# A change to a kernel

A Trainium2 kernel in Tile for eight cores. Each change is traced through the code before it is run; then its result is given, and at the end why.

## The inputs

From the reference program:

~~~python
kernel_name = 'mk_seq_preln_d1_jaxref_r4_2655cb'
~~~

The reference program's inputs, by name, type and shape, before any split over the cores:

~~~text
L0_attn_x: bfloat16 [8, 1024, 256]
L0_attn_W_dt: bfloat16 [256, 256]
L0_attn_b_dt: bfloat16 [256]
L0_attn_W_B: bfloat16 [8, 256]
L0_attn_W_C: bfloat16 [8, 256]
L0_attn_A_log: bfloat16 [256, 8]
L0_attn_D_param: bfloat16 [256]
L0_ffn_gate_w: bfloat16 [15, 256]
L0_ffn_fc1_w: bfloat16 [15, 512, 256]
L0_ffn_fc1_b: bfloat16 [15, 512]
L0_ffn_geglu_mult: bfloat16 [15, 256]
L0_ffn_fc2_w: bfloat16 [15, 256, 256]
L0_ffn_fc2_b: bfloat16 [15, 256]
L0_ffn_s_fc1_w: bfloat16 [1024, 256]
L0_ffn_s_fc1_b: bfloat16 [1024]
L0_ffn_s_geglu_mult: bfloat16 [512]
L0_ffn_s_fc2_w: bfloat16 [256, 512]
L0_ffn_s_fc2_b: bfloat16 [256]
~~~

## The kernel

This version passes the check below. Parts that the changes do not touch are left out, as marked.

~~~python
import concourse.tile as tile
from concourse import mybir
from concourse import bass
from concourse.masks import make_identity, make_upper_triangular
from contextlib import ExitStack
AF = mybir.ActivationFunctionType
OP = mybir.AluOpType
F32 = mybir.dt.float32
BF = mybir.dt.bfloat16
AX = mybir.AxisListType
L, D, N, E, F, FS = 1024, 256, 8, 15, 256, 512
NT = L // 128
CH = [(0, 256), (256, 256), (512, 256), (768, 128), (896, 128)]
LD = [(0, 256), (256, 256), (512, 256), (768, 256)]
GRP = [0, 0, 1]
UN = [(0, 2), (2, 2), (4, 3), (7, 1)]
CAP = [160, 128]
GTOK = [512, 384]
NCH = len(CH)
HMAX = 20.0
THR = 0.99 * HMAX * HMAX
def input_shard_spec():
    return {"L0_attn_x": (("core_a", "core_b", "hbm"), None, None)}
def kernel(tc, ins, outs):
    nc = tc.nc
    out = outs[0]
    ins = {k: (v[:, :, :] if len(v.shape) == 3 else v[:, :] if len(v.shape) == 2 else v[:]) for k, v in ins.items()}
    x = ins["L0_attn_x"]
    with ExitStack() as es:
        cp = es.enter_context(tc.sbuf_pool(name="const", bufs=1))
        sm = es.enter_context(tc.sbuf_pool(name="small", bufs=4))
        rt = es.enter_context(tc.sbuf_pool(name="route", bufs=2))
        ps = es.enter_context(tc.psum_pool(name="psmm", bufs=4))
        pa = es.enter_context(tc.psum_pool(name="psacc", bufs=1))
        p2 = es.enter_context(tc.psum_pool(name="pssm", bufs=2))
        dr = es.enter_context(tc.tile_pool(name="dram", bufs=1, space=bass.MemoryType.DRAM))
        pl_ = es.enter_context(tc.psum_pool(name="pstl", bufs=1))
        wks = ExitStack()
        wk = wks.enter_context(tc.sbuf_pool(name="wk", bufs=2))
        nc.scalar.preload_act_table_set("softplus")
        xs = cp.tile([128, NT, D], BF, name="xs")
# ... lines 42 to 44 left out
        wbc = cp.tile([32, D], BF, name="wbc")
        wdt = cp.tile([128, 2, D], BF, name="wdt")
        ve = cp.tile([4, 128], BF, name="ve")
        alog = cp.tile([128, 2, N], BF, name="alog")
        nc.scalar.dma_start(out=wdt[:], in_=ins["L0_attn_W_dt"].rearrange("(h p) d -> p h d", p=128))
        nc.scalar.dma_start(out=wbc[0:8, :], in_=ins["L0_attn_W_B"])
        nc.scalar.dma_start(out=wbc[8:16, :], in_=ins["L0_attn_W_C"])
        nc.scalar.dma_start(out=wbc[16:31, :], in_=ins["L0_ffn_gate_w"])
        nc.scalar.dma_start(out=ve[0:2, :], in_=ins["L0_attn_b_dt"].rearrange("(h p) -> h p", p=128))
        nc.scalar.dma_start(out=ve[2:4, :], in_=ins["L0_attn_D_param"].rearrange("(h p) -> h p", p=128))
        nc.scalar.dma_start(out=alog[:], in_=ins["L0_attn_A_log"].rearrange("(h p) n -> p h n", p=128))
        ident = cp.tile([128, 128], BF, name="ident")
        make_identity(nc, ident[:])
        tri = cp.tile([128, 128], BF, name="tri")
        make_upper_triangular(nc, tri[:], val=1.0, diag=False)
        ones = cp.tile([128, 128], BF, name="ones")
        nc.gpsimd.memset(ones[:], 1.0)
        mhalf = cp.tile([128, NT], F32, name="mhalf")
        nc.gpsimd.memset(mhalf[:], -0.5)
        c_, r_ = (0.1 + 0.001) / 2, (0.1 - 0.001) / 2
        kt = 0.5 / (r_ + 1e-8)
        cb = cp.tile([128, 1], F32, name="cb")
        nc.gpsimd.memset(cb[:], -c_ * kt)
        ioE = cp.tile([128, E], F32, name="ioE")
        for e in range(E):
            nc.gpsimd.memset(ioE[:, e:e + 1], float(e))
        fl = cp.tile([128, 12], F32, name="fl")
        nc.gpsimd.memset(fl[:], 0.0)
        fs = cp.tile([128, 5], F32, name="fs")
        fb = cp.tile([128, 16], BF, name="fb")
        nc.gpsimd.memset(fb[:], 0.0)
        fi = cp.tile([1, 1], mybir.dt.int32, name="fi")
        zt = cp.tile([128, 512], BF, name="zt")
        nc.gpsimd.memset(zt[:], 0.0)
        pwm = ps.tile([128, 512], F32, name="pwm", tag="mm")
        for i in range(14):
            nc.tensor.matmul(pwm[:], lhsT=zt[:, 0:128], rhs=zt[:], start=True, stop=True)
        mv = cp.tile([128, NT, 2], F32, name="mv")
        rstd = cp.tile([128, NT], F32, name="rstd")
        xln = rt.tile([128, NT, D], BF, name="xln", tag="xn", bufs=1)
        xlnT = cp.tile([128, 2, L], BF, name="xlnT")
        wdtT = cp.tile([128, 2, D], BF, name="wdtT")
        wbcT = cp.tile([128, 2, 32], BF, name="wbcT")
        bcT = cp.tile([16, L], BF, name="bcT")
        bcd = dr.tile([16, L], BF, name="bcd")
        cbd = dr.tile([16, L], BF, name="cbd")
        dt = cp.tile([128, 2, L], F32, name="dt")
        vf = cp.tile([128, 4], F32, name="vf")
        pt = ps.tile([128, 4], BF, name="pv", tag="mm")
        nc.tensor.transpose(pt[:], ve[:], ident[0:4, 0:4])
        nc.vector.tensor_copy(vf[:], pt[:])
        pt = ps.tile([128, 2, D], BF, name="pt", tag="mm")
        for h in range(2):
            for g in range(2):
                nc.tensor.transpose(pt[:, h, g * 128:(g + 1) * 128], wdt[:, g, h * 128:(h + 1) * 128], ident[:])
        nc.scalar.copy(wdtT[:], pt[:])
        pt = ps.tile([128, 2, 32], BF, name="pt", tag="mm")
        for h in range(2):
            nc.tensor.transpose(pt[:, h, 0:31], wbc[0:31, h * 128:(h + 1) * 128], ident[0:31, 0:31])
        nc.scalar.copy(wbcT[:, :, 0:31], pt[:, :, 0:31])
        sp = None
        for g in range(2):
            js = slice(g * 4, (g + 1) * 4)
            sl = slice(g * 512, (g + 1) * 512)
            for j in range(g * 4, (g + 1) * 4):
                st = sm.tile([128, 6], F32, name="st")
# ... lines 111 to 117 left out
            pt = ps.tile([128, 2, 512], BF, name="pt", tag="mm")
# ... lines 119 to 123 left out
            pb = pa.tile([16, 512], F32, name="pb", tag="acc")
# ... lines 125 to 128 left out
            for h in range(2):
                pz = ps.tile([128, 512], F32, name="pz", tag="mm")
# ... lines 131 to 133 left out
        As = cp.tile([128, 2, N], F32, name="As")
        Ar = cp.tile([128, 2, N], F32, name="Ar")
        dtx = cp.tile([128, 2, L], BF, name="dtx")
        with tc.issue_after(sp.ins):
            nc.scalar.activation(out=As[:], in_=alog[:], func=AF.Tanh, scale=0.5 / (5.0 + 1e-8))
            nc.scalar.activation(out=As[:], in_=As[:], func=AF.Exp, scale=10.0)
            kA = -0.5 / (8.0 + 1e-8)
            nc.vector.tensor_scalar(out=Ar[:], in0=As[:], scalar1=kA, scalar2=None, op0=OP.mult)
            for g in range(2):
                sl = slice(g * 512, (g + 1) * 512)
                nc.scalar.activation(out=dt[:, :, sl], in_=dt[:, :, sl], func=AF.Tanh, scale=kt, bias=cb[:])
                nc.vector.tensor_scalar(out=dt[:, :, sl], in0=dt[:, :, sl], scalar1=r_ / 0.5, scalar2=c_, op0=OP.mult, op1=OP.add)
                nc.vector.tensor_tensor(out=dtx[:, :, sl], in0=dt[:, :, sl], in1=xlnT[:, :, sl], op=OP.mult)
        dgD = cp.tile([128, 2, 128], BF, name="dgD")
        for h in range(2):
            nc.gpsimd.tensor_scalar(out=dgD[:, h, :], in0=ident[:], scalar1=vf[:, 2 + h:3 + h], scalar2=None, op0=OP.mult)
        def load_bc(c):
            t0, TC = LD[c]
            sl = slice(t0, t0 + TC)
            BB = wk.tile([128, N, TC], BF, name="BB")
            CC = wk.tile([128, N, TC], BF, name="CC")
            nc.sync.dma_start(out=BB[:], in_=bcd[0:8, sl].partition_broadcast(128))
            i = nc.sync.dma_start(out=CC[:], in_=bcd[8:16, sl].partition_broadcast(128))
            return BB, CC, i
        bc = [load_bc(0), load_bc(1)]
        vl = cp.tile([102, 128], BF, name="vl")
        b2 = cp.tile([16, D], BF, name="b2")
        s1T = cp.tile([128, 2, 2 * FS], BF, name="s1T")
        s2T = cp.tile([128, 4, D], BF, name="s2T")
        w1T = cp.tile([128, E, 2, 2 * F], BF, name="w1T")
        w2T = cp.tile([128, E, 2, D], BF, name="w2T")
        xsds, ysds = [], []
        for g in range(2):
            xsds.append(dr.tile([E * CAP[g] + GTOK[g], D], BF, name=f"xsd{g}"))
            ysds.append(dr.tile([E * CAP[g] + GTOK[g], D], BF, name=f"ysd{g}"))
        def zero(g):
            rows = E * CAP[g] // 120 // 2
            return nc.sync.dma_start(out=xsds[g][0:E * CAP[g], :].rearrange("(p j r) d -> p j (r d)", p=120, r=2),
                                     in_=zt[0:120].unsqueeze(1).to_broadcast([120, rows, 512]))
        with tc.issue_after(bc[1][2].ins):
            nc.sync.dma_start(out=vl[0:60, :], in_=ins["L0_ffn_fc1_b"].rearrange("e (q p) -> (e q) p", p=128))
            nc.sync.dma_start(out=vl[60:90, :], in_=ins["L0_ffn_geglu_mult"].rearrange("e (q p) -> (e q) p", p=128))
            nc.sync.dma_start(out=vl[90:98, :], in_=ins["L0_ffn_s_fc1_b"].rearrange("(q p) -> q p", p=128))
            nc.sync.dma_start(out=vl[98:102, :], in_=ins["L0_ffn_s_geglu_mult"].rearrange("(q p) -> q p", p=128))
            nc.sync.dma_start(out=b2[0:15, :], in_=ins["L0_ffn_fc2_b"])
            nc.sync.dma_start(out=b2[15:16, :], in_=ins["L0_ffn_s_fc2_b"].rearrange("(a d) -> a d", a=1))
            zl = zero(0)
            nc.sync.dma_start_transpose(out=s1T[:], in_=ins["L0_ffn_s_fc1_w"])
            nc.sync.dma_start_transpose(out=s2T[:], in_=ins["L0_ffn_s_fc2_w"])
        def weights(e0, e1):
            for e in range(e0, e1):
                nc.sync.dma_start_transpose(out=w1T[:, e], in_=ins["L0_ffn_fc1_w"][e])
                i = nc.sync.dma_start_transpose(out=w2T[:, e], in_=ins["L0_ffn_fc2_w"][e])
            return i
        with tc.issue_after(zl.ins):
            wi = weights(0, 5)
        vlf = cp.tile([128, 102], F32, name="vlf")
        ptv = ps.tile([128, 102], BF, name="ptv", tag="mm")
        nc.tensor.transpose(ptv[:], vl[:], ident[0:102, 0:102])
        nc.vector.tensor_copy(vlf[:], ptv[:])
        x2 = cp.tile([128, NT, D], F32, name="x2")
        xn = rt.tile([128, NT, D], BF, name="xn", bufs=1)
        x2nT = cp.tile([128, 2, L], BF, name="x2nT")
        hprev = [None, None]
        mv2 = cp.tile([128, NT, 2], F32, name="mv2")
        rs2 = cp.tile([128, NT], F32, name="rs2")
        das, dbs, hhs, hcs, pys = {}, {}, {}, {}, {}
        def da(c, h):
            t0, TC = LD[c]
            sl = slice(t0, t0 + TC)
            d = wk.tile([128, N * TC], F32, name="da", bufs=4)
            v = d[:].rearrange("p (s n t) -> p s n t", s=2, n=N) if c == 3 else d[:].rearrange("p (s n t) -> p s n t", s=1, n=N)
            for n in range(N):
                nc.scalar.activation(out=v[:, :, n, :], in_=dt[:, h, sl].rearrange("p (s t) -> p s t", s=v.shape[1]), func=AF.Tanh, scale=Ar[:, h, n:n + 1])
            nc.scalar.activation(out=d[:], in_=d[:], func=AF.Exp, scale=8.0 / 0.5)
            das[c, h] = v
            if c == 3:
                das[4, h] = v[:, 1:2]
        def dbx(c, h):
            t0, TC = LD[c]
            sl = slice(t0, t0 + TC)
            d = wk.tile([128, N * TC], BF, name="db")
            if c == 3:
                v = d[:].rearrange("p (s n t) -> p s n t", s=2, n=N)
                for i in range(2):
                    nc.vector.tensor_tensor(out=v[:, i], in0=bc[c][0][:, :, i * 128:(i + 1) * 128],
                                            in1=dtx[:, h, t0 + i * 128:t0 + (i + 1) * 128].unsqueeze(1).to_broadcast([128, N, 128]), op=OP.mult)
                dbs[4, h] = v[:, 1:2]
            else:
                v = d[:].rearrange("p (s n t) -> p s n t", s=1, n=N)
                nc.vector.tensor_tensor(out=v[:, 0], in0=bc[c][0][:], in1=dtx[:, h, sl].unsqueeze(1).to_broadcast([128, N, TC]), op=OP.mult)
            dbs[c, h] = v
        def scan(c, h):
            TC = CH[c][1]
            a, b = das[c, h][:, 0], dbs[c, h][:, 0]
            if c > 0:
                t8 = sm.tile([128, N], F32, name="t8")
                nc.vector.tensor_tensor(out=t8[:], in0=a[:, :, 0], in1=hprev[h][:], op=OP.mult)
                nc.vector.tensor_tensor(out=b[:, :, 0], in0=b[:, :, 0], in1=t8[:], op=OP.add)
            nc.vector.memset(a[:, :, 0:1], 0.0)
            hh = wk.tile([128, N, TC], BF, name="hh", bufs=2)
            nc.vector.tensor_tensor_scan(out=hh[:].rearrange("p n t -> p (n t)"), data0=a.rearrange("p n t -> p (n t)"),
                                         data1=b.rearrange("p n t -> p (n t)"), initial=0.0, op0=OP.mult, op1=OP.add)
            if c < NCH - 1:
                hl = sm.tile([128, N], BF, name=f"hl{h}")
                nc.vector.tensor_copy(hl[:], hh[:, :, TC - 1])
                hprev[h] = hl
            hhs[c, h] = hh
        def hcm(c, h, eng):
            TC = CH[c][1]
            CC = bc[min(c, 3)][1]
            o = 128 if c == 4 else 0
            hc = wk.tile([128, N, TC], BF, name=f"hc{h}", bufs=1)
            eng.tensor_tensor(out=hc[:], in0=hhs[c, h][:], in1=CC[:, :, o:o + TC], op=OP.mult)
            hcs[c, h] = hc
        def ymm(c, h):
            t0, TC = CH[c]
            J, j0 = TC // 128, t0 // 128
            k0 = (-t0) % 10
            nt = (TC - k0 + 9) // 10
            pgm = ps.tile([128, 32], F32, name="pgm", tag="mm")
            for n in range(N):
                v = hhs[c, h][:, n, k0::10]
                nc.tensor.matmul(pgm[0:nt, 0:nt], lhsT=v, rhs=v, start=n == 0, stop=n == N - 1)
            nc.vector.tensor_reduce(out=fl[0:nt, 2 * c + h:2 * c + h + 1], in_=pgm[0:nt, 0:nt], axis=AX.X, op=OP.max)
            if h == 0:
                pys[c] = p2.tile([128, J, D], F32, name="py", tag="sm")
            for jj in range(J):
                j = j0 + jj
                pyj[j] = pys[c][:, jj, :]
                o = pys[c][:, jj, h * 128:(h + 1) * 128]
                nc.tensor.matmul(o, lhsT=xlnT[:, h, j * 128:(j + 1) * 128], rhs=dgD[:, h, :], start=True, stop=False)
                nc.tensor.matmul(o, lhsT=ident[:], rhs=xs[:, j, h * 128:(h + 1) * 128], start=False, stop=False)
                for n in range(N):
                    nc.tensor.matmul(o, lhsT=hcs[c, h][:, n, jj * 128:(jj + 1) * 128], rhs=ident[:], start=False, stop=n == N - 1)
        def x2copy(c):
            t0, TC = CH[c]
            nc.scalar.copy(x2[:, t0 // 128:(t0 + TC) // 128, :], pys[c][:])
        pyj = {}
        plrs = {}
        def bn(u):
            j0, J = UN[u]
            for j in range(j0, j0 + J):
                st = sm.tile([128, 6], F32, name="st")
                nc.vector.bn_stats(st[:], pyj[j])
                nc.vector.bn_aggr(mv2[:, j, :], st[:])
            js = slice(j0, j0 + J)
            nc.vector.tensor_scalar(out=rs2[:, js], in0=mv2[:, js, 1], scalar1=1e-5, scalar2=None, op0=OP.add)
            nc.gpsimd.tensor_tensor(out=rs2[:, js], in0=rs2[:, js], in1=mhalf[:, js], op=OP.pow)
        def norm(u):
            j0, J = UN[u]
            t0, TC = j0 * 128, J * 128
            for j in range(j0, j0 + J):
                nc.vector.tensor_scalar(out=xn[:, j, :], in0=pyj[j], scalar1=mv2[:, j, 0:1], scalar2=rs2[:, j:j + 1], op0=OP.subtract, op1=OP.mult)
        def norm2(u):
            j0, J = UN[u]
            t0, TC = j0 * 128, J * 128
            pt = ps.tile([128, 2, TC], BF, name="pt", tag="mm")
            for jj in range(J):
                for h in range(2):
                    nc.tensor.transpose(pt[:, h, jj * 128:(jj + 1) * 128], xn[:, j0 + jj, h * 128:(h + 1) * 128], ident[:])
            (nc.scalar.copy if u == 2 else nc.vector.tensor_copy)(x2nT[:, :, t0:t0 + TC], pt[:])
            plr = ps.tile([128, 2, J + 1, 16], F32, name="plr", tag="mm")
            plrs[u] = plr
            for jj in range(J):
                j = j0 + jj
                for h in range(2):
                    nc.tensor.matmul(plr[:, 0, jj, 0:E], lhsT=x2nT[:, h, j * 128:(j + 1) * 128], rhs=wbcT[:, h, 16:31], start=h == 0, stop=h == 1)
        mkb = cp.tile([128, NT, E], BF, name="mkb")
        RT = {}
        lgA = cp.tile([128, NT, E], F32, name="lgA")
        m8A = cp.tile([128, NT, 8], F32, name="m8A")
        MA = cp.tile([128, NT, 3, E], BF, name="MA")
        def route1(c):
            j0, J = UN[c]
            dense = c == 3
            plr = plrs[c]
            js = slice(j0, j0 + J)
            lg, m8, M = lgA[:, js], m8A[:, js], MA[:, js]
            nc.vector.tensor_copy(lg, plr[:, 0, 0:J, 0:E])
            ix = rt.tile([128, J, 8], mybir.dt.uint32, name="ix")
            for jj in range(J):
                nc.vector.max(m8[:, jj, :], lg[:, jj, :])
            for jj in range(J):
                nc.vector.max_index(ix[:, jj, :], m8[:, jj, :], lg[:, jj, :])
            ixf = rt.tile([128, J, 3], F32, name="ixf")
            nc.vector.tensor_copy(ixf[:], ix[:, :, 0:3])
            sh4 = [128, J, 3, E]
            nc.vector.tensor_tensor(out=M, in0=ioE[:].unsqueeze(1).unsqueeze(1).to_broadcast(sh4),
                                    in1=ixf[:].unsqueeze(3).to_broadcast(sh4), op=OP.is_equal)
            with nc.allow_low_precision("sums of one-hot rows"):
                nc.vector.tensor_reduce(out=mkb[:, js, :], in_=M.rearrange("p j k e -> p j e k"), axis=AX.X, op=OP.add)
            RT[c] = dict(M=M)
            if not dense:
                first = UN[GRP.index(GRP[c])][0]
                for jj in range(J):
                    j = j0 + jj
                    for i in range(first, j):
                        nc.tensor.matmul(plr[:, 1, jj, 0:E], lhsT=ones[:], rhs=mkb[:, i, :], start=i == first, stop=False)
                    nc.tensor.matmul(plr[:, 1, jj, 0:E], lhsT=tri[:], rhs=mkb[:, j, :], start=j == first, stop=True)
                if c > 0:
                    for i in range(first, j0 + J):
                        nc.tensor.matmul(plr[:, 1, J, 0:E], lhsT=ones[:], rhs=mkb[:, i, :], start=i == first, stop=i == j0 + J - 1)
        def route2(c):
            j0, J = UN[c]
            g = GRP[c]
            sh4 = [128, J, 3, E]
            sh3 = [128, J, E]
            rk = rt.tile([128, J, E], F32, name="rk")
            nc.vector.scalar_tensor_tensor(out=rk[:], in0=ioE[:].unsqueeze(1).to_broadcast(sh3), scalar=float(CAP[g]), in1=plrs[c][:, 1, 0:J, 0:E], op0=OP.mult, op1=OP.add)
            t4 = rt.tile([128, J, 3, E], F32, name="t4", bufs=1)
            nc.vector.tensor_tensor(out=t4[:], in0=RT[c]["M"], in1=rk[:].unsqueeze(2).to_broadcast(sh4), op=OP.mult)
            posf = rt.tile([128, J, 3], F32, name="posf")
            nc.vector.tensor_reduce(out=posf[:], in_=t4[:], axis=AX.X, op=OP.add)
            posu = rt.tile([128, J * 3], mybir.dt.uint32, name="posu", bufs=4)
            nc.vector.tensor_copy(posu[:], posf[:].rearrange("p j k -> p (j k)"))
            RT[c]["posu"] = posu
            if c > 0:
                nc.vector.tensor_reduce(out=fl[:, 9 + c:10 + c], in_=plrs[c][:, 1, J, 0:E], axis=AX.X, op=OP.max)
        def scatter(c):
            j0, J = UN[c]
            g = GRP[c]
            for jj in range(J):
                for k in range(3):
                    i = jj * 3 + k
                    sc = nc.gpsimd.indirect_dma_start(out=xsds[g][:, :], out_offset=bass.IndirectOffsetOnAxis(ap=RT[c]["posu"][:, i:i + 1], axis=0),
                                                      in_=xn[:, j0 + jj, :], in_offset=None).ins
                    tc.declare_no_dep(sc, group=f"sc{g}", reason="the scatters write distinct rows")
                    tc.add_to_no_dep_group(f"sc{g}", sc)
                    yield
        def route3():
            J = NT
            sh4 = [128, J, 3, E]
            sh3 = [128, J, E]
            df = rt.tile([128, J, E], F32, name="df", bufs=1)
            nc.vector.tensor_tensor(out=df[:], in0=lgA[:], in1=m8A[:, :, 0:1].to_broadcast(sh3), op=OP.subtract)
            yield
            ex = rt.tile([128, J, E], F32, name="ex", bufs=1)
            nc.scalar.activation(out=df[:], in_=df[:], func=AF.Tanh, scale=0.5)
            dn = rt.tile([128, J, E], F32, name="dn", bufs=1)
            nc.vector.tensor_scalar(out=dn[:], in0=df[:], scalar1=-1.0, scalar2=1.0, op0=OP.mult, op1=OP.add)
            yield
            nc.vector.reciprocal(dn[:], dn[:])
            yield
            nc.vector.scalar_tensor_tensor(out=ex[:], in0=df[:], scalar=1.0, in1=dn[:], op0=OP.add, op1=OP.mult)
            yield
            z = rt.tile([128, J], F32, name="z", bufs=1)
            nc.vector.tensor_reduce(out=z[:], in_=ex[:], axis=AX.X, op=OP.add)
            yield
            nc.vector.tensor_tensor(out=ex[:], in0=ex[:], in1=mkb[:], op=OP.mult)
            yield
            s3 = rt.tile([128, J], F32, name="s3", bufs=1)
            nc.vector.tensor_reduce(out=s3[:], in_=ex[:], axis=AX.X, op=OP.add)
            yield
            nc.vector.scalar_tensor_tensor(out=s3[:], in0=z[:], scalar=1e-20, in1=s3[:], op0=OP.mult, op1=OP.add)
            yield
            nc.vector.reciprocal(s3[:], s3[:])
            yield
            comb = rt.tile([128, J, 16], BF, name="comb", bufs=1)
            nc.vector.memset(comb[:, :, 15:16], 1.0)
            yield
            nc.vector.tensor_tensor(out=ex[:], in0=ex[:], in1=s3[:].unsqueeze(2).to_broadcast(sh3), op=OP.mult)
            yield
            nc.vector.tensor_copy(comb[:, :, 0:E], ex[:])
            yield
            t5 = rt.tile([128, J, 3, E], BF, name="t5", bufs=1)
            nc.vector.tensor_tensor(out=t5[:], in0=MA[:], in1=comb[:, :, 0:E].unsqueeze(2).to_broadcast(sh4), op=OP.mult)
            yield
            w = rt.tile([128, J, 3], F32, name="w", bufs=1)
            nc.vector.tensor_reduce(out=w[:], in_=t5[:], axis=AX.X, op=OP.add)
            yield
            RT["w"] = w
            RT["ex"] = ex
            RT["comb"] = comb
        def route3b():
            J = NT
            comb = RT["comb"]
            cbT = rt.tile([16, L], BF, name="cbT", bufs=1)
            ptc = ps.tile([16, L], BF, name="ptc", tag="mm")
            for jj in range(J):
                nc.tensor.transpose(ptc[:, jj * 128:(jj + 1) * 128], comb[:, jj, :], ident[:])
            nc.vector.tensor_copy(cbT[:], ptc[:])
            RT["cbT"] = cbT
        def fold(e, eng):
            for q in range(2):
                m = vlf[:, 60 + 2 * e + q:61 + 2 * e + q]
                if eng is nc.scalar:
                    nc.scalar.activation(out=w2T[:, e, q, :], in_=w2T[:, e, q, :], func=AF.Copy, scale=m)
                else:
                    eng.tensor_scalar(out=w2T[:, e, q, :], in0=w2T[:, e, q, :], scalar1=m, scalar2=None, op0=OP.mult)
        def fold_s():
            for q in range(4):
                nc.vector.tensor_scalar(out=s2T[:, q, :], in0=s2T[:, q, :], scalar1=vlf[:, 98 + q:99 + q], scalar2=None, op0=OP.mult)
        def gate(a, ge, px, b, dve, xb):
            if dve:
                nc.vector.scalar_tensor_tensor(out=a, in0=px, scalar=b, in1=ge, op0=OP.add, op1=OP.mult)
            else:
                nc.scalar.activation(out=xb, in_=px, func=AF.Identity, bias=b)
        sha = {}
        def shared1(c, dve):
            t0, TC = CH[c]
            sl = slice(t0, t0 + TC)
            a = wk.tile([128, 4, TC], BF, name="as")
            sha[c] = a
            for q2 in range(2):
                pg = ps.tile([128, 2, TC], F32, name="pg", tag="mm")
                px = ps.tile([128, 2, TC], F32, name="px", tag="mm")
                for i in range(2):
                    q = q2 * 2 + i
                    for k in range(2):
                        nc.tensor.matmul(pg[:, i, :], lhsT=s1T[:, k, FS + q * 128:FS + (q + 1) * 128], rhs=x2nT[:, k, sl], start=k == 0, stop=k == 1)
                for i in range(2):
                    q = q2 * 2 + i
                    for k in range(2):
                        nc.tensor.matmul(px[:, i, :], lhsT=s1T[:, k, q * 128:(q + 1) * 128], rhs=x2nT[:, k, sl], start=k == 0, stop=k == 1)
                ge = wk.tile([128, 2, TC], BF, name="ge")
                xb = wk.tile([128, 2, TC], BF, name="xb") if not dve else ge
                for i in range(2):
                    q = q2 * 2 + i
                    nc.scalar.activation(out=ge[:, i, :], in_=pg[:, i, :], func=AF.Gelu, bias=vlf[:, 94 + q:95 + q])
                    gate(a[:, q, :], ge[:, i, :], px[:, i, :], vlf[:, 90 + q:91 + q], dve, xb[:, i, :])
                if not dve:
                    nc.gpsimd.tensor_tensor(out=a[:, q2 * 2:q2 * 2 + 2, :], in0=ge[:], in1=xb[:], op=OP.mult)
        def shared2(c):
            t0, TC = CH[c]
            J, j0 = TC // 128, t0 // 128
            a = sha[c]
            pc = p2.tile([128, J, D], F32, name="pc", tag="sm")
            for jj in range(J):
                nc.tensor.matmul(pc[:, jj, :], lhsT=RT["cbT"][:, (j0 + jj) * 128:(j0 + jj + 1) * 128], rhs=b2[:], start=True, stop=False)
                for q in range(4):
                    nc.tensor.matmul(pc[:, jj, :], lhsT=a[:, q, jj * 128:(jj + 1) * 128], rhs=s2T[:, q, :], start=False, stop=q == 3)
            js = slice(j0, j0 + J)
            nc.vector.tensor_tensor(out=x2[:, js, :], in0=pc[:], in1=x2[:, js, :], op=OP.add)
        NE = [3, 5]
        def xload(g):
            ne = NE[g]
            for e0 in range(0, E, ne):
                xT = wk.tile([128, 2, ne * CAP[g]], BF, name=f"xT{g}", tag="db" if g == 1 and e0 < 10 else "xT", bufs=2)
                nc.sync.dma_start_transpose(out=xT[:], in_=xsds[g][e0 * CAP[g]:(e0 + ne) * CAP[g], :])
                yield xT
        def experts(g, xts):
            C = CAP[g]
            ne = NE[g]
            tail = C - 128
            st = {}
            def second(e):
                a, ysb, pt2 = st.pop(e)
                i3 = e % ne
                e0 = e - i3
                py = pa.tile([128, D], F32, name="pyy", tag="acc")
                for q in range(2):
                    nc.tensor.matmul(py[:], lhsT=a[:, q, 0:128], rhs=w2T[:, e, q, :], start=q == 0, stop=q == 1)
                nc.scalar.copy(ysb[:, i3, :], py[:])
                if tail:
                    for q in range(2):
                        nc.tensor.matmul(pt2[i3 * 32:(i3 + 1) * 32, :], lhsT=a[:, q, 128:C], rhs=w2T[:, e, q, :], start=q == 0, stop=q == 1,
                                         tile_position=(0, i3 * 32))
                if i3 == ne - 1:
                    nc.sync.dma_start(out=ysds[g][e0 * C:(e0 + ne) * C, :].rearrange("(e c) d -> c e d", c=C)[0:128], in_=ysb[:])
                    if tail:
                        yst = wk.tile([96, D], BF, name="yst")
                        nc.scalar.copy(yst[:], pt2[0:96, :])
                        for i in range(ne):
                            nc.sync.dma_start(out=ysds[g][(e0 + i) * C + 128:(e0 + i + 1) * C, :], in_=yst[i * 32:(i + 1) * 32, :])
            lag = 1 + g
            for e0 in range(0, E, ne):
                xT = next(xts)
                ysb = wk.tile([128, ne, D], BF, name="ysb")
                pt2 = pl_.tile([128, D], F32, name="pt2", tag="tl") if tail else None
                for e in range(e0, e0 + ne):
                    o = (e - e0) * C
                    if g == 0:
                        pg = ps.tile([128, 2, C], F32, name="pg", tag="mm")[:]
                        px = ps.tile([128, 2, C], F32, name="px", tag="mm")[:]
                    else:
                        pe = ps.tile([128, 4, C], F32, name="peb", tag="mm")
                        pg, px = pe[:, 0:2], pe[:, 2:4]
                    for q in range(2):
                        for k in range(2):
                            nc.tensor.matmul(pg[:, q, :], lhsT=w1T[:, e, k, F + q * 128:F + (q + 1) * 128], rhs=xT[:, k, o:o + C], start=k == 0, stop=k == 1)
                    for q in range(2):
                        for k in range(2):
                            nc.tensor.matmul(px[:, q, :], lhsT=w1T[:, e, k, q * 128:(q + 1) * 128], rhs=xT[:, k, o:o + C], start=k == 0, stop=k == 1)
                    dve = g == 1 or e >= 10
                    ge = wk.tile([128, 2, C], BF, name="gee")
                    xb = ge if dve else wk.tile([128, 2, C], BF, name="xbe")
                    a = wk.tile([128, 2, C], BF, name="ae", bufs=3)
                    for q in range(2):
                        nc.scalar.activation(out=ge[:, q, :], in_=pg[:, q, :], func=AF.Gelu, bias=vlf[:, 4 * e + 2 + q:4 * e + 3 + q])
                    for q in range(2):
                        gate(a[:, q, :], ge[:, q, :], px[:, q, :], vlf[:, 4 * e + q:4 * e + q + 1], dve, xb[:, q, :])
                    if not dve:
                        nc.gpsimd.tensor_tensor(out=a[:], in0=ge[:], in1=xb[:], op=OP.mult)
                    st[e] = (a, ysb, pt2)
                    if e >= lag:
                        second(e - lag)
                    yield
            for e in range(E - lag, E):
                second(e)
        def dense_last():
# ... lines 535 to 537 left out
            fin = wk.tile([128, 1, D], BF, name="find", bufs=1)
            def second(e):
                a = st.pop(e)
                py = pa.tile([128, D], F32, name="pyd", tag="acc")
                for q in range(2):
                    nc.tensor.matmul(py[:], lhsT=a[:, q, :], rhs=w2T[:, e, q, :], start=q == 0, stop=q == 1)
                o = fin[:, 0, :] if e == E - 1 else x2[:, j, :]
                nc.vector.scalar_tensor_tensor(out=o, in0=py[:], scalar=RT["ex"][:, j, e:e + 1], in1=x2[:, j, :], op0=OP.mult, op1=OP.add)
            for e in range(E):
                pe = ps.tile([128, 4, 128], F32, name="pe", tag="mm")
                for q in (2, 3, 0, 1):
                    for k in range(2):
                        nc.tensor.matmul(pe[:, q, :], lhsT=w1T[:, e, k, q * 128:(q + 1) * 128], rhs=x2nT[:, k, t0:t0 + 128], start=k == 0, stop=k == 1)
                ge = wk.tile([128, 2, 128], BF, name="ged", bufs=2)
                a = wk.tile([128, 2, 128], BF, name="ad", bufs=3)
# ... lines 553 to 562 left out
        def combine(c):
            t0, TC = CH[c]
            J, j0 = TC // 128, t0 // 128
            u = min(c, 2)
            g = GRP[u]
            fin = wk.tile([128, J, D], BF, name="fin", bufs=3) if c < 3 else wk.tile([128, 1, D + 16], BF, name="fin3", bufs=1)
            RT["fin", c] = fin
            gtt = wk.tile([128, 8, D], BF, name="gtt", tag=("hh", "hh", "hc0", "hc1")[c], bufs=(2, 2, 1, 1)[c])
            for jj in range(J):
                for k in range(3):
                    ii = (j0 + jj - UN[u][0]) * 3 + k
                    nc.gpsimd.indirect_dma_start(out=gtt[:, jj * 3 + k, :], out_offset=None, in_=ysds[g][:, :],
                                                 in_offset=bass.IndirectOffsetOnAxis(ap=RT[u]["posu"][:, ii:ii + 1], axis=0))
            yield
            for jj in range(J):
                j = j0 + jj
                for k in range(3):
                    o = fin[:, jj, 0:D] if k == 2 else x2[:, j, :]
                    nc.vector.scalar_tensor_tensor(out=o, in0=gtt[:, jj * 3 + k, :], scalar=RT["w"][:, j, k:k + 1], in1=x2[:, j, :], op0=OP.mult, op1=OP.add)
                    yield None
            yield fin
        def send(c, fin):
            t0, TC = CH[c]
            J = TC // 128
            W = fin.shape[-1]
            every = wk.tile([128, 8, J, W], BF, name="every", tag="da", bufs=4)
# ... lines 589 to 592 left out
            for i in range(2):
                if J == 2:
                    sel, rr, tt = every[:, :, i, 0:D], slice(0, 8), t0 + i * 128
                else:
                    sel, rr, tt = every[:, i * 4:(i + 1) * 4, 0, 0:D], slice(i * 4, (i + 1) * 4), t0
                nc.sync.dma_start(out=out[rr, tt:tt + 128, :].rearrange("r p d -> p r d"), in_=sel)
            return every
        def flags():
            nc.gpsimd.tensor_tensor(out=fs[:], in0=fl[:, 0:10:2], in1=fl[:, 1:10:2], op=OP.add)
            nc.gpsimd.tensor_scalar(out=fb[:, 0:5], in0=fs[:], scalar1=THR, scalar2=None, op0=OP.is_ge)
            for g in range(2):
                nc.gpsimd.tensor_scalar(out=fb[:, 5 + g:6 + g], in0=fl[:, 10 + g:11 + g], scalar1=CAP[g] + 0.5, scalar2=None, op0=OP.is_ge)
        def flags_sum():
            pf = ps.tile([128, 16], F32, name="pf", tag="mm")
            nc.tensor.matmul(pf[:], lhsT=ones[:], rhs=fb[:], start=True, stop=True)
            nc.scalar.copy(RT["fin", 3][:, 0, D:D + 16], pf[:])
        def slow():
            V, P, A, T = nc.vector, nc.gpsimd, nc.scalar, nc.tensor
            with tc.sbuf_pool(name="fb1", bufs=1) as f1:
                onf = f1.tile([128, 128], F32, name="onf")
                V.memset(onf[:], 1.0)
                half = f1.tile([128, 1], F32, name="half")
                V.memset(half[:], 0.5)
                cs = f1.tile([128, 2 * N], F32, name="cs")
                for c in range(4):
                    t0 = c * 256
                    sl = slice(t0, t0 + 256)
                    B_ = f1.tile([128, N, 256], BF, name="B_")
                    C_ = f1.tile([128, N, 256], BF, name="C_")
                    nc.sync.dma_start(out=B_[:], in_=bcd[0:8, sl].partition_broadcast(128))
                    nc.sync.dma_start(out=C_[:], in_=bcd[8:16, sl].partition_broadcast(128))
                    a = f1.tile([128, 2 * N, 256], F32, name="a_")
                    b = f1.tile([128, 2 * N, 256], F32, name="b_")
                    hf = f1.tile([128, 2 * N, 256], F32, name="hf")
                    hc = f1.tile([128, 2 * N, 256], BF, name="hc_")
                    for h in range(2):
                        for n in range(N):
                            A.activation(out=a[:, h * N + n, :], in_=dt[:, h, sl], func=AF.Tanh, scale=Ar[:, h, n:n + 1])
                        V.tensor_tensor(out=b[:, h * N:(h + 1) * N, :], in0=B_[:], in1=dtx[:, h, sl].unsqueeze(1).to_broadcast([128, N, 256]), op=OP.mult)
                    A.activation(out=a[:], in_=a[:], func=AF.Exp, scale=16.0)
                    lo = 0
                    while lo < 256:
# ... lines 635 to 637 left out
                        sa = f1.tile([128, 2 * N * 10], F32, name="sa", bufs=2)
                        sb = f1.tile([128, 2 * N * 10], F32, name="sb", bufs=2)
                        sh = f1.tile([128, 2 * N * 10], F32, name="sh", bufs=2)
# ... lines 641 to 643 left out
                        if t0 + lo > 0:
                            t8 = f1.tile([128, 2 * N], F32, name="t8_", bufs=2)
# ... lines 646 to 650 left out
                        if hit < 256:
                            sq = f1.tile([128, 2 * N], F32, name="sq", bufs=2)
                            s1 = f1.tile([128, 1], F32, name="s1", bufs=2)
                            s2 = f1.tile([128, 1], F32, name="s2", bufs=2)
                            V.tensor_tensor(out=sq[:], in0=cs[:], in1=cs[:], op=OP.mult)
                            V.tensor_reduce(out=s1[:], in_=sq[:], axis=AX.X, op=OP.add)
                            pn = ps.tile([128, 1], F32, name="pn", tag="mm")
# ... lines 658 to 669 left out
                    for jj in range(2):
                        j = c * 2 + jj
                        py = p2.tile([128, D], F32, name="pys", tag="sm")
# ... lines 673 to 679 left out
                        st = sm.tile([128, 6], F32, name="st")
# ... lines 681 to 684 left out
                        xq = f1.tile([128, D], BF, name="xq", bufs=2)
                        V.tensor_scalar(out=xq[:], in0=x2[:, j, :], scalar1=mv2[:, j, 0:1], scalar2=rs2[:, j:j + 1], op0=OP.subtract, op1=OP.mult)
                        pt = ps.tile([128, 2, 128], BF, name="pts", tag="mm")
# ... lines 688 to 690 left out
                        pl = ps.tile([128, E], F32, name="pls", tag="mm")
# ... lines 692 to 694 left out
            with tc.sbuf_pool(name="fb2", bufs=1) as f1:
                sh3, sh4 = [128, NT, E], [128, NT, 3, E]
                ix = f1.tile([128, NT, 8], mybir.dt.uint32, name="ix_")
                ixf = f1.tile([128, NT, 3], F32, name="ixf_")
# ... lines 699 to 703 left out
                mk = f1.tile(sh3, F32, name="mk_")
                V.tensor_reduce(out=mk[:], in_=MA[:].rearrange("p j k e -> p j e k"), axis=AX.X, op=OP.add)
                ex = f1.tile(sh3, F32, name="ex_")
                V.tensor_tensor(out=ex[:], in0=lgA[:], in1=m8A[:, :, 0:1].to_broadcast(sh3), op=OP.subtract)
                A.activation(out=ex[:], in_=ex[:], func=AF.Exp)
                z = f1.tile([128, NT], F32, name="z_")
                s3 = f1.tile([128, NT], F32, name="s3_")
# ... lines 711 to 715 left out
                comb = f1.tile([128, NT, 16], BF, name="comb_")
                V.memset(comb[:, :, 15:16], 1.0)
                V.tensor_tensor(out=comb[:, :, 0:E], in0=ex[:], in1=s3[:].unsqueeze(2).to_broadcast(sh3), op=OP.mult)
                cbT = f1.tile([16, L], BF, name="cbT_")
                ptc = ps.tile([16, L], BF, name="ptc_", tag="mm")
# ... lines 721 to 724 left out
                fn = f1.tile([128, NT, D], BF, name="fn")
                ev = f1.tile([128, 8, NT, D], BF, name="ev")
                for g in range(L // 256):
                    sl = slice(g * 256, (g + 1) * 256)
                    CB = f1.tile([128, E, 256], BF, name="CB", bufs=2)
                    nc.sync.dma_start(out=CB[:], in_=cbd[0:15, sl].partition_broadcast(128))
                    accs = [p2.tile([128, D], F32, name="accs", tag="sm") for _ in range(2)]
# ... lines 732 to 734 left out
                    def unit(wT, ox, og, bx, bg, cw, w2, last):
                        px = ps.tile([128, 2, 256], F32, name="px_", tag="mm")
                        pg = ps.tile([128, 2, 256], F32, name="pg_", tag="mm")
# ... lines 738 to 742 left out
                        ge = f1.tile([128, 2, 256], BF, name="ge_", bufs=2)
                        aa = f1.tile([128, 2, 256], BF, name="aa_", bufs=2)
# ... lines 745 to 765 left out
        V, P, A = nc.vector, nc.gpsimd, nc.scalar
        ET = mybir.EngineType
        with tc.manual_schedule(engines={ET.DVE, ET.Activation, ET.Pool, ET.PE}):
            def adv(gen, n=1):
                r = None
                for _ in range(n):
                    r = next(gen, None)
                return r
            da(0, 0); dbx(0, 0); dbx(0, 1); da(0, 1)
            with tc.issue_after(wi.ins):
                bc.append(load_bc(2))
            with tc.issue_after(bc[2][2].ins):
                wi = weights(5, 11)
            scan(0, 0); hcm(0, 0, P); ymm(0, 0); da(1, 0)
# ... lines 780 to 783 left out
            norm(0); norm2(0); ymm(1, 0); ymm(1, 1); fold_s(); x2copy(0); da(3, 0)
            with tc.issue_after(wi.ins):
                bc.append(load_bc(3))
            with tc.issue_after(bc[3][2].ins):
                wi = weights(11, E)
            with tc.issue_after(wi.ins):
                zero(1)
            fold(0, P); fold(1, P)
            route1(0); bn(1); dbx(2, 0); route2(0); norm(1); norm2(1); x2copy(1)
            S = scatter(0); adv(S, 9); da(3, 1)
            dbx(2, 1); route1(1); fold(5, V); fold(6, V); route2(1)
            S = scatter(1); adv(S, 9)
            xts = xload(0)
            EA = experts(0, xts)
            scan(2, 0); hcm(2, 0, V); fold(2, A); fold(3, A); fold(4, A)
            shared1(0, True)
            scan(2, 1); hcm(2, 1, V); dbx(3, 0); dbx(3, 1); fold(7, P); fold(8, V)
            adv(EA, 2); ymm(2, 0)
# ... lines 802 to 806 left out
            S = scatter(2); norm(3); adv(S, 9); fold(13, V); norm2(3); x2copy(4); adv(EA); fold(14, V); route1(3)
            R3 = route3()
            adv(EA, 20)
            xts = iter(list(xload(1)))
            shared1(1, True)
            EB = experts(1, xts)
            C0 = combine(0); C1 = combine(1); C2 = combine(2); C3 = combine(3)
# ... lines 814 to 830 left out
            send(1, f1)
            shared1(2, True); shared1(3, True); shared2(2); shared2(3); shared1(4, True)
            DL = dense_last()
            flags()
# ... lines 835 to 844 left out
            fr = sm.tile([1, 1], F32, name="fr", bufs=1)
# ... lines 846 to 853 left out
~~~

## The check

Each version is built for the chip and then run in the instruction-level simulator with its race detector on. The run must end, and the outputs must be finite and agree with the reference within bounds. A version can fail by a data race, a semaphore race, a deadlock, NaN or inf, wrong values, a read of memory that it has not written, or a refusal by the build. The simulator fills memory that was never written with NaN and refuses most reads of bytes that still belong to an earlier tile. Tile gives a tile its slot at its first write; tiles of one tag take their slots in the order in which the code first writes them, while other ready work may be reordered; a deadlock over slots is found when the kernel is built. The race detector takes semaphore waits and drains, with what follows from them, as order. Queue order serves between TensorE's matmuls and transposes, except in the row-tile case below; on another engine it does not order a compute instruction's write after an earlier compute instruction's read, whatever the distance. It also counts as data races, when nothing orders them, two engines on one PSUM bank and 32-partition quadrant, reads included; two matmuls from different row tiles of one tiling mode into one bank and quadrant; and two Pool instructions in which different Q7 cores both read or both write the same 16 partitions, the cores being counted from each operand's start partition. A wait on an engine's compute instruction covers its earlier compute instructions. Most reads of SBUF or PSUM bytes last written under another tensor's name are refused, padding included.

## Change 1, to the kernel above

~~~diff
--- before.py
+++ after.py
@@ -17,6 +17,7 @@
 CAP = [160, 128]
 GTOK = [512, 384]
 NCH = len(CH)
+BIG = 4096
 HMAX = 20.0
 THR = 0.99 * HMAX * HMAX
 def input_shard_spec():
@@ -68,17 +69,23 @@
         ioE = cp.tile([128, E], F32, name="ioE")
         for e in range(E):
             nc.gpsimd.memset(ioE[:, e:e + 1], float(e))
-        fl = cp.tile([128, 12], F32, name="fl")
+        fl = cp.tile([128, 13], F32, name="fl")
         nc.gpsimd.memset(fl[:], 0.0)
         fs = cp.tile([128, 5], F32, name="fs")
         fb = cp.tile([128, 16], BF, name="fb")
         nc.gpsimd.memset(fb[:], 0.0)
         fi = cp.tile([1, 1], mybir.dt.int32, name="fi")
+        ebase = cp.tile([1, 2, E], BF, name="ebase")
+        lim = cp.tile([128, 2, E], F32, name="lim")
+        for g in range(2):
+            nc.gpsimd.tensor_scalar(out=ebase[:, g, :], in0=ioE[0:1, :], scalar1=float(CAP[g]), scalar2=None, op0=OP.mult)
+            nc.gpsimd.tensor_scalar(out=lim[:, g, :], in0=ioE[:], scalar1=float((1 - BIG) * CAP[g]), scalar2=float(-BIG * (CAP[g] - 1)), op0=OP.mult, op1=OP.add)
+        tlb = pl_.tile([128, 512], F32, name="tlb")
         zt = cp.tile([128, 512], BF, name="zt")
         nc.gpsimd.memset(zt[:], 0.0)
         pwm = ps.tile([128, 512], F32, name="pwm", tag="mm")
         for i in range(14):
-            nc.tensor.matmul(pwm[:], lhsT=zt[:, 0:128], rhs=zt[:], start=True, stop=True)
+            nc.tensor.matmul((tlb if i == 0 else pwm)[:], lhsT=zt[:, 0:128], rhs=zt[:], start=True, stop=True)
         mv = cp.tile([128, NT, 2], F32, name="mv")
         rstd = cp.tile([128, NT], F32, name="rstd")
         xln = rt.tile([128, NT, D], BF, name="xln", tag="xn", bufs=1)
@@ -164,8 +171,8 @@
         w2T = cp.tile([128, E, 2, D], BF, name="w2T")
         xsds, ysds = [], []
         for g in range(2):
-            xsds.append(dr.tile([E * CAP[g] + GTOK[g], D], BF, name=f"xsd{g}"))
-            ysds.append(dr.tile([E * CAP[g] + GTOK[g], D], BF, name=f"ysd{g}"))
+            xsds.append(dr.tile([E * CAP[g], D], BF, name=f"xsd{g}"))
+            ysds.append(dr.tile([E * CAP[g], D], BF, name=f"ysd{g}"))
         def zero(g):
             rows = E * CAP[g] // 120 // 2
             return nc.sync.dma_start(out=xsds[g][0:E * CAP[g], :].rearrange("(p j r) d -> p j (r d)", p=120, r=2),
@@ -251,11 +258,10 @@
             J, j0 = TC // 128, t0 // 128
             k0 = (-t0) % 10
             nt = (TC - k0 + 9) // 10
-            pgm = ps.tile([128, 32], F32, name="pgm", tag="mm")
+            o = 256 + (c * 2 + h) * 26 if c < 3 else 412 + ((c - 3) * 2 + h) * 13
             for n in range(N):
                 v = hhs[c, h][:, n, k0::10]
-                nc.tensor.matmul(pgm[0:nt, 0:nt], lhsT=v, rhs=v, start=n == 0, stop=n == N - 1)
-            nc.vector.tensor_reduce(out=fl[0:nt, 2 * c + h:2 * c + h + 1], in_=pgm[0:nt, 0:nt], axis=AX.X, op=OP.max)
+                nc.tensor.matmul(tlb[0:nt, o:o + nt], lhsT=v, rhs=v, start=n == 0, stop=n == N - 1)
             if h == 0:
                 pys[c] = p2.tile([128, J, D], F32, name="py", tag="sm")
             for jj in range(J):
@@ -293,7 +299,7 @@
                 for h in range(2):
                     nc.tensor.transpose(pt[:, h, jj * 128:(jj + 1) * 128], xn[:, j0 + jj, h * 128:(h + 1) * 128], ident[:])
             (nc.scalar.copy if u == 2 else nc.vector.tensor_copy)(x2nT[:, :, t0:t0 + TC], pt[:])
-            plr = ps.tile([128, 2, J + 1, 16], F32, name="plr", tag="mm")
+            plr = ps.tile([128, 2, J, 16], F32, name="plr", tag="mm")
             plrs[u] = plr
             for jj in range(J):
                 j = j0 + jj
@@ -310,7 +316,7 @@
             plr = plrs[c]
             js = slice(j0, j0 + J)
             lg, m8, M = lgA[:, js], m8A[:, js], MA[:, js]
-            nc.vector.tensor_copy(lg, plr[:, 0, 0:J, 0:E])
+            nc.vector.tensor_copy(lg, plr[:, 0, :, 0:E])
             ix = rt.tile([128, J, 8], mybir.dt.uint32, name="ix")
             for jj in range(J):
                 nc.vector.max(m8[:, jj, :], lg[:, jj, :])
@@ -328,28 +334,31 @@
                 first = UN[GRP.index(GRP[c])][0]
                 for jj in range(J):
                     j = j0 + jj
+                    nc.tensor.matmul(plr[:, 1, jj, 0:E], lhsT=ones[0:1, :], rhs=ebase[:, GRP[c], :], start=True, stop=False)
                     for i in range(first, j):
-                        nc.tensor.matmul(plr[:, 1, jj, 0:E], lhsT=ones[:], rhs=mkb[:, i, :], start=i == first, stop=False)
-                    nc.tensor.matmul(plr[:, 1, jj, 0:E], lhsT=tri[:], rhs=mkb[:, j, :], start=j == first, stop=True)
-                if c > 0:
-                    for i in range(first, j0 + J):
-                        nc.tensor.matmul(plr[:, 1, J, 0:E], lhsT=ones[:], rhs=mkb[:, i, :], start=i == first, stop=i == j0 + J - 1)
+                        nc.tensor.matmul(plr[:, 1, jj, 0:E], lhsT=ones[:], rhs=mkb[:, i, :], start=False, stop=False)
+                    nc.tensor.matmul(plr[:, 1, jj, 0:E], lhsT=tri[:], rhs=mkb[:, j, :], start=False, stop=True)
         def route2(c):
             j0, J = UN[c]
             g = GRP[c]
             sh4 = [128, J, 3, E]
             sh3 = [128, J, E]
             rk = rt.tile([128, J, E], F32, name="rk")
-            nc.vector.scalar_tensor_tensor(out=rk[:], in0=ioE[:].unsqueeze(1).to_broadcast(sh3), scalar=float(CAP[g]), in1=plrs[c][:, 1, 0:J, 0:E], op0=OP.mult, op1=OP.add)
+            nc.vector.scalar_tensor_tensor(out=rk[:], in0=plrs[c][:, 1, :, 0:E], scalar=float(BIG), in1=lim[:, g:g + 1, :].to_broadcast(sh3), op0=OP.mult, op1=OP.add)
+            nc.vector.tensor_tensor(out=rk[:], in0=rk[:], in1=plrs[c][:, 1, :, 0:E], op=OP.max)
             t4 = rt.tile([128, J, 3, E], F32, name="t4", bufs=1)
             nc.vector.tensor_tensor(out=t4[:], in0=RT[c]["M"], in1=rk[:].unsqueeze(2).to_broadcast(sh4), op=OP.mult)
             posf = rt.tile([128, J, 3], F32, name="posf")
             nc.vector.tensor_reduce(out=posf[:], in_=t4[:], axis=AX.X, op=OP.add)
-            posu = rt.tile([128, J * 3], mybir.dt.uint32, name="posu", bufs=4)
+            posu = rt.tile([128, J * 3], mybir.dt.uint32, name="posu")
             nc.vector.tensor_copy(posu[:], posf[:].rearrange("p j k -> p (j k)"))
             RT[c]["posu"] = posu
-            if c > 0:
-                nc.vector.tensor_reduce(out=fl[:, 9 + c:10 + c], in_=plrs[c][:, 1, J, 0:E], axis=AX.X, op=OP.max)
+            RT[c]["posf"] = posf
+        def gather_rows(c):
+            posg = rt.tile([128, UN[c][1] * 3], mybir.dt.uint32, name="posg", bufs=3)
+            nc.gpsimd.tensor_scalar(out=posg[:], in0=RT[c]["posf"][:].rearrange("p j k -> p (j k)"), scalar1=float(E * CAP[GRP[c]] - 1), scalar2=None, op0=OP.min)
+            nc.vector.tensor_reduce(out=fl[:, 10 + c:11 + c], in_=RT[c]["posf"][:], axis=AX.XY, op=OP.max)
+            RT[c]["posg"] = posg
         def scatter(c):
             j0, J = UN[c]
             g = GRP[c]
@@ -357,7 +366,7 @@
                 for k in range(3):
                     i = jj * 3 + k
                     sc = nc.gpsimd.indirect_dma_start(out=xsds[g][:, :], out_offset=bass.IndirectOffsetOnAxis(ap=RT[c]["posu"][:, i:i + 1], axis=0),
-                                                      in_=xn[:, j0 + jj, :], in_offset=None).ins
+                                                      in_=xn[:, j0 + jj, :], in_offset=None, bounds_check=E * CAP[g] - 1, oob_is_err=False).ins
                     tc.declare_no_dep(sc, group=f"sc{g}", reason="the scatters write distinct rows")
                     tc.add_to_no_dep_group(f"sc{g}", sc)
                     yield
@@ -500,7 +509,7 @@
             for e0 in range(0, E, ne):
                 xT = next(xts)
                 ysb = wk.tile([128, ne, D], BF, name="ysb")
-                pt2 = pl_.tile([128, D], F32, name="pt2", tag="tl") if tail else None
+                pt2 = tlb[:, 0:D] if tail else None
                 for e in range(e0, e0 + ne):
                     o = (e - e0) * C
                     if g == 0:
@@ -572,7 +581,7 @@
                 for k in range(3):
                     ii = (j0 + jj - UN[u][0]) * 3 + k
                     nc.gpsimd.indirect_dma_start(out=gtt[:, jj * 3 + k, :], out_offset=None, in_=ysds[g][:, :],
-                                                 in_offset=bass.IndirectOffsetOnAxis(ap=RT[u]["posu"][:, ii:ii + 1], axis=0))
+                                                 in_offset=bass.IndirectOffsetOnAxis(ap=RT[u]["posg"][:, ii:ii + 1], axis=0))
             yield
             for jj in range(J):
                 j = j0 + jj
@@ -598,10 +607,11 @@
                 nc.sync.dma_start(out=out[rr, tt:tt + 128, :].rearrange("r p d -> p r d"), in_=sel)
             return every
         def flags():
+            nc.vector.tensor_reduce(out=fl[0:26, 0:6], in_=tlb[0:26, 256:412].rearrange("p (c t) -> p c t", t=26), axis=AX.X, op=OP.max)
+            nc.vector.tensor_reduce(out=fl[0:13, 6:10], in_=tlb[0:13, 412:464].rearrange("p (c t) -> p c t", t=13), axis=AX.X, op=OP.max)
             nc.gpsimd.tensor_tensor(out=fs[:], in0=fl[:, 0:10:2], in1=fl[:, 1:10:2], op=OP.add)
             nc.gpsimd.tensor_scalar(out=fb[:, 0:5], in0=fs[:], scalar1=THR, scalar2=None, op0=OP.is_ge)
-            for g in range(2):
-                nc.gpsimd.tensor_scalar(out=fb[:, 5 + g:6 + g], in0=fl[:, 10 + g:11 + g], scalar1=CAP[g] + 0.5, scalar2=None, op0=OP.is_ge)
+            nc.gpsimd.tensor_scalar(out=fb[:, 5:8], in0=fl[:, 10:13], scalar1=BIG - 0.5, scalar2=None, op0=OP.is_ge)
         def flags_sum():
             pf = ps.tile([128, 16], F32, name="pf", tag="mm")
             nc.tensor.matmul(pf[:], lhsT=ones[:], rhs=fb[:], start=True, stop=True)
@@ -793,6 +803,7 @@
             S = scatter(0); adv(S, 9); da(3, 1)
             dbx(2, 1); route1(1); fold(5, V); fold(6, V); route2(1)
             S = scatter(1); adv(S, 9)
+            gather_rows(0); gather_rows(1)
             xts = xload(0)
             EA = experts(0, xts)
             scan(2, 0); hcm(2, 0, V); fold(2, A); fold(3, A); fold(4, A)
@@ -807,6 +818,7 @@
             S = scatter(2); norm(3); adv(S, 9); fold(13, V); norm2(3); x2copy(4); adv(EA); fold(14, V); route1(3)
             R3 = route3()
             adv(EA, 20)
+            gather_rows(2)
             xts = iter(list(xload(1)))
             shared1(1, True)
             EB = experts(1, xts)
~~~

### Trace

1. The hunks in order.
   - `BIG = 4096` is new.
   - `fl` grows from 12 to 13 columns. `ebase` [1,2,15] BF, `lim` [128,2,15] F32 and the PSUM tile `tlb` [128,512] F32 in `pl_` are new. The first warm-up matmul now writes `tlb`.
   - `xsds` and `ysds` lose their `GTOK` rows.
   - `ymm` writes its Gram blocks into `tlb` columns 256 and up. `pgm` and its reduction go.
   - `plr` loses its extra slice. `route1` seeds ranks with `ebase` and drops the count matmuls.
   - `route2` computes `rk` in two operations, drops `posu` to two buffers and keeps `posf`. `gather_rows` makes `posg`.
   - The scatter gets a bounds check, `pt2` becomes `tlb[:, 0:D]`, and the gather uses `posg`.
   - `flags` reduces `tlb`, and `fb[:, 5:8]` holds three overflow flags.

2. PSUM space. `ps` 4, `pa` 1, `p2` 2 and `pl_` 1 make 8 banks. `tlb` is 512 × 4 = 2048 bytes, one bank. The old tag `tl` is gone, so `pl_` still holds one tag. `tlb` gets its slot at matmul i = 0, and `pwm` gets its slot at i = 1. The total stays at 8.

3. SBUF growth is a few hundred bytes per partition: `ebase`, `lim` and three `posg`, less two `posu`. No total can be formed from the printed lines.

4. Seeds. `ioE` is written by Pool memsets before both new Pool operations, and all operands start at partition 0, so each core meets its own partitions. `ebase` holds 160·e, which is 32·5e with 5e ≤ 70, and 128·e; both fit BF16 exactly. Its only reader is `ebase[:, GRP[c], :]`, and partition 0 is all it has. `lim` covers 128 partitions, both g.

5. Gram columns. c=0: k0=0, nt=265//10=26. c=1: k0=4, nt=261//10=26. c=2: k0=8, nt=257//10=25. c=3: k0=2, nt=135//10=13. c=4: k0=4, nt=133//10=13. The offsets are 256, 282, … 386 (ending at 412), then 412, 425, 438, 451 (ending at 464). Nothing overlaps, and columns 0 to 255 stay for `pt2`.

6. Does `flags` read unwritten bytes? For c=2 it reads row 25 and column 25 of each block, which no Gram matmul writes. The warm-up matmul with i = 0 covers all 128 partitions and 512 columns with zeros under the name `tlb`, so they read as 0. Each written row has a nonnegative diagonal, so the extra zero does not change its maximum. Row 25 gives 0, the same as the old memset of `fl`. Output columns 2c+h match: 0 to 5, then 6 to 9.

7. Do shared written-bits spoil accumulation? By the Trainium skill, a starting matmul clears bits over the bank and the quadrants written, but not data. The eight Gram matmuls run back to back, as do the two `pt2` matmuls of each expert, and manual scheduling covers PE. No group is open when another starts, so finished sums survive the later clears.

8. Row tiles in `tlb`. The warm-up, Gram and `pt2` matmuls all have K=128, and the tail uses `tile_position=(0, i3 * 32)`, which varies only the column tile. No second row tile exists there.

9. Different engines on the `tlb` bank. ACT reads `pt2[0:96, :]` while later Gram matmuls on PE write the same bank. Tile serializes same-bank pairs of engines within one tensor, and both are `tlb`. The DVE read in `flags` against the last ACT copy also has a data chain: that copy feeds `yst`, its store to `ysds`, the gather, and DVE's combine arithmetic, whose result is sent before `flags()`. The next `pt2` write also follows the copy by a tracked dependency. With lag 1, `second(2)` copies at e=3 and `second(3)` writes at e=4, so code order gives no cycle.

10. Rank matmuls. For c=1, jj=0: the seed starts, `ones` with tiles i=0,1 accumulates, then `tri` with j=2 stops. For c=0, jj=0: seed, then `tri`. For c=2, first is 4: j=6 adds tiles 4, 5, then `tri`. Each slice is one contiguous group. The K=1 seed followed by K=128 matmuls in one bank: is this a row-tile race? K=1 uses row tile 0 of a smaller mode and the others the full array, so they are not different row tiles of one mode; queue order serves. The logits of `plr[:, 0]` keep their data.

11. Arithmetic of `rk`. With p = CAP·e + r, 4096·p + lim = CAP·e + 4096·(r − CAP + 1). At r = CAP−1 that is CAP·e, below p; at r = CAP it is CAP·e + 4096. The maximum therefore gives p for kept tokens and at least 4096 for overflow. Largest intermediate: 4096·(2240+511) = 11,268,096, below 2^24; |lim| reaches about 9.82 million. All are exact in fp32. Each of the two DVE operations has one PSUM input. The shapes [128,J,15] agree, and `lim[:, g:g + 1, :]` broadcasts over J.

12. Is an overflow row dangerous? The bound is E·CAP−1, 2399 or 1919, and overflow values exceed both, so the scatter drops them. `posg` clamps them to that last row, which expert 14's store writes: the tail rows for CAP 160, `ysb` for 128. The zero fill covers exactly the shrunken `xsds`. `xload` ends at E·CAP, so no access leaves either buffer.

13. `posu` with two buffers. `route2(2)` reuses the slot of unit 0. Its readers are the six scatters of unit 0, all issued earlier by `adv(S, 9)`, and the gathers no longer read `posu`. Tile waits for those DMAs. The no-dep group concerns scatters against each other.

14. `posf` has two slots. `gather_rows(0)` and `gather_rows(1)` come after `route2(1)`; unit 2's first write takes unit 0's slot. The call `route2(2)` lies in left-out lines, but the printed order puts it after these reads, since no `norm2(2)` is printed before them. `gather_rows(2)` reads after it. `posg` has three slots for three units, so none is reused.

15. Consumers. `combine` looks up `posg` when first advanced, after all three calls. The Pool minimum is on SBUF, giving integers into uint32. `fl[:, 10 + c:11 + c]` uses columns 10, 11, 12 of 13. The XY maximum gives one value per partition. Threshold 4095.5 separates 2399 from 4096. `fb` column 7 was zero and is summed by the same `ones` matmul over 16 columns. The reader of those sums is left out.

16. Slots of tag `mm`: `pgm` disappears and `plr` keeps its place, with its last reader for units 0 to 2 in `route2` and the count reduction gone. Fewer slots are demanded, so no new cycle arises.

17. Weighing. No fault closes against the printed lines. The riskiest access is the DVE read of `tlb[0:26, 256:412]`, including bytes that no Gram matmul writes; the warm-up write through `(tlb if i == 0 else pwm)[:]` closes it, with Tile's same-bank ordering for the engines. What remains is the builder's acceptance of the new arguments. The forecast is a pass.

Verdict before the run: it passes the check (chance of passing: 84 in 100).

### Result

The version passed the check.

## Why change 1 passed

A near version read memory that it had not written, or went out of bounds:

~~~text
concourse.bass_interp.WorkerFailure: Worker process crashed during simulation: 1 (exit code 1), 2 (exit code 1), 3 (exit code 1), 4 (exit code 1), 5 (exit code 1), 6 (exit code 1), 7 (exit code 1), 8 (exit code 1)
Worker 1 raised RuntimeError: Attempt to read data for psum tensor tlb_179 (id: 1) accessed memory that's partially uninitialized
(The other workers' errors are in this exception's `raised`, and on stderr.)
~~~

From that version to this one:

~~~diff
--- before.py
+++ after.py
@@ -86,5 +86,5 @@
         pwm = ps.tile([128, 512], F32, name="pwm", tag="mm")
         for i in range(14):
-            nc.tensor.matmul(pwm[:], lhsT=zt[:, 0:128], rhs=zt[:], start=True, stop=True)
+            nc.tensor.matmul((tlb if i == 0 else pwm)[:], lhsT=zt[:, 0:128], rhs=zt[:], start=True, stop=True)
         mv = cp.tile([128, NT, 2], F32, name="mv")
         rstd = cp.tile([128, NT], F32, name="rstd")
~~~

The easiest place to break is the reduction in `flags`, which reads `tlb[0:26, 256:412]` as six blocks of 26 by 26. For c=2, `nt = (TC - k0 + 9) // 10` is 257 // 10 = 25, so the two blocks at 360 and 386 lack row 25 and column 25: no Gram matmul writes them. The line that keeps the read legal is `nc.tensor.matmul((tlb if i == 0 else pwm)[:], lhsT=zt[:, 0:128], rhs=zt[:], start=True, stop=True)` at i = 0, which writes all 128 partitions and 512 columns of `tlb` with zeros before anything else.

The near version differs only there: its fourteen matmuls all write `pwm[:]`. Its run stops with "Attempt to read data for psum tensor tlb_179 (id: 1) accessed memory that's partially uninitialized". The message names the tensor, not the reader. By elimination it is the reduction over the 26-wide blocks: the tail matmuls write all of `pt2[0:96, :]` before ACT copies it, and the Gram matmuls for c=3 and c=4 write all of `tlb[0:13, 412:464]`. The deciding rule is the check's: a VectorE reduction may not read memory never written.

The zeros are harmless to the result, because each Gram row has a nonnegative diagonal, and later starting matmuls, by the Trainium skill's PSUM page, clear written-bits but not data.

On a chip. No chip run of this version is shown, and a pass in the simulator leaves that open.

The trace in hindsight. The forecast was right. Step 6 decided it: it found row 25 and column 25 unwritten for c=2 and closed them with the warm-up matmul at i = 0, which the near version's message confirms. Step 5's counts recompute: 26, 26, 25, 13, 13, ending at 464. Step 11's 4096·(2240+511) = 11,268,096 also recomputes. Step 14 rested on left-out lines for the call of `route2(2)`, and step 15 left the reader of `fb`'s sums open. Step 10's judgement on the K=1 seed matmul rested on an inference about row tiles; the pass shows only that the simulator accepts it. The pass also settles the build's acceptance of `bounds_check` and `oob_is_err=False`. The printed lines do not show whether any expert's capacity overflows in the run.

To carry over. When several accumulators of unequal size are packed into one PSUM tile and reduced with one uniform block shape, count the bytes of the smallest block and find the write that covers the rest before the read.
